# A change to a kernel

A Trainium2 kernel in raw Bass. Each change is traced through the code before it is run; then its result is given, and at the end why.

## The kernel

This version passes the check below.

~~~python
from contextlib import ExitStack
import concourse.bass as bass
from concourse import mybir
ALU = mybir.AluOpType
ACT = mybir.ActivationFunctionType
F32 = mybir.dt.float32
I32 = mybir.dt.int32
P = 128
Q = 32
TABLES = 26
F = TABLES + 1
HALF = F // 2
PAIRS = HALF * F
CH = 3
KP = PAIRS // CH
BLK = P // Q
GRP = 4
BANK = 512
def pair_order():
    rows = []
    for step in range(1, HALF + 1):
        for f in range(F):
            lo, hi = sorted((f, (f + step) % F))
            rows.append(lo * F - lo * (lo + 1) // 2 + hi - lo - 1)
    return rows
def dlrm(nc, bottom, ids, tables, w_pairs, w_bottom, b1, w2, b2, w3, out):
    B, D = bottom.shape
    N1 = w_pairs.shape[1]
    N2 = w2.shape[1]
    T = B // P
    K2 = N1 // P
    GROUPS = [range(f, min(f + GRP, F)) for f in range(0, F, GRP)]
    NG = len(GROUPS)
    QB = Q // 2
    with ExitStack() as ctx:
        def sb(name, shape, dt=F32):
            return ctx.enter_context(nc.sbuf_tensor(name, shape, dt))
        def ps(name, shape):
            return ctx.enter_context(nc.psum_tensor(name, shape, F32))
        def sem(name):
            return ctx.enter_context(nc.semaphore(name))
        idx = sb("idx", [P, T, TABLES], I32)
        rows = sb("rows", [P, T, F, D])
        ident = sb("ident", [P, P])
        emb = sb("emb", [P, T, P * F + 8])
        gram = sb("gram", [P, 2, F + HALF, Q])
        pairs = sb("pairs", [P, 2, PAIRS])
        zt = sb("zt", [P, 2, CH, P])
        h1 = sb("h1", [P, 2, N1])
        h1t = sb("h1t", [P, 2, K2, P])
        h2 = sb("h2", [P, 2, N2])
        prod = sb("prod", [P, 2, N2])
        y = sb("y", [P, T])
        w1s = sb("w1s", [P, CH + 1, N1])
        w2s = sb("w2s", [P, K2, N2])
        w3s = sb("w3s", [P, N2])
        b2s = sb("b2s", [1, N2])
        ones = sb("ones", [1, P])
        psT = [ps(f"psT{i}", [P, BANK]) for i in range(2)]
        psG = ps("psG", [P, 2, BANK])
        psA = ps("psA", [P, BANK])
        psB = ps("psB", [P, BANK])
        ids_in = sem("ids_in")
        bottom_in = sem("bottom_in")
        w1_in = sem("w1_in")
        w2_in = sem("w2_in")
        w3_in = sem("w3_in")
        rows_in = [[sem(f"rows_in_{t}_{g}") for g in range(NG)] for t in range(T)]
        ident_zero = sem("ident_zero")
        ident_ok = sem("ident_ok")
        pads_ok = sem("pads_ok")
        turned = sem("turned")
        emb_ok = sem("emb_ok")
        gram_ok = sem("gram_ok")
        gram_out = sem("gram_out")
        wrap_ok = sem("wrap_ok")
        pairs_ok = sem("pairs_ok")
        zt_ps = sem("zt_ps")
        zt_ok = sem("zt_ok")
        h1_ps = sem("h1_ps")
        h1_ok = sem("h1_ok")
        h1t_ps = sem("h1t_ps")
        h1t_ok = sem("h1t_ok")
        h2_ps = sem("h2_ps")
        h2_ok = sem("h2_ok")
        y_ok = sem("y_ok")
        y_out = sem("y_out")
        block = ctx.enter_context(nc.Block())
        @block.sync
        def _(sp):
            sp.dma_start(idx[:], ids.rearrange("(t p) f -> p t f", p=P)).then_inc(ids_in, 16)
            sp.dma_start(rows[:, :, 0, :], bottom.rearrange("(t p) d -> p t d", p=P)).then_inc(bottom_in, 16)
            sp.dma_start(w1s[0:KP, 0:CH, :], w_pairs.rearrange("(c k) n -> k c n", k=KP)).then_inc(w1_in, 16)
            sp.dma_start(w1s[:, CH, :], w_bottom).then_inc(w1_in, 16)
            sp.dma_start(w1s[KP:KP + 1, 0, :], b1.rearrange("(a n) -> a n", a=1)).then_inc(w1_in, 16)
            sp.dma_start(w2s[:], w2.rearrange("(c k) n -> k c n", k=P)).then_inc(w2_in, 16)
            sp.dma_start(b2s[:], b2.rearrange("(a n) -> a n", a=1)).then_inc(w2_in, 16)
            sp.dma_start(w3s[:], w3.rearrange("n a -> a n").to_broadcast((P, N2))).then_inc(w3_in, 16)
            for t in range(T):
                sp.wait_ge(y_ok, t + 1)
                sp.dma_start(out[t * P:(t + 1) * P, :], y[:, t:t + 1]).then_inc(y_out, 16)
            sp.wait_ge(y_out, 16 * T)
        @block.gpsimd
        def _(pool):
            nc.gpsimd.memset(ident[:], 0.0).then_inc(ident_zero, 1)
            pool.wait_ge(ident_zero, 1)
            nc.gpsimd.affine_select(out=ident[:], in_=ident[:], compare_op=ALU.not_equal, fill=1.0, base=0,
                                    pattern=[[-1, P]], channel_multiplier=1).then_inc(ident_ok, 1)
            pool.wait_ge(ids_in, 16)
            for t in range(T):
                for g, group in enumerate(GROUPS):
                    for f in group:
                        if f:
                            nc.gpsimd.indirect_dma_start(
                                rows[:, t, f, :], None, tables[f - 1],
                                bass.IndirectOffsetOnAxis(idx[:, t, f - 1:f], 0)).then_inc(rows_in[t][g], 16)
        @block.tensor
        def _(pe):
            def turn(t, g):
                n = t * NG + g
                if g == 0:
                    pe.wait_ge(bottom_in, 16)
                pe.wait_ge(rows_in[t][g], 16 * len([f for f in GROUPS[g] if f]))
                if n >= 2:
                    pe.wait_ge(emb_ok, n - 1)
                for i, f in enumerate(GROUPS[g]):
                    last = nc.tensor.transpose(psT[n % 2][:, i * P:(i + 1) * P], rows[:, t, f, :], ident[:])
                last.then_inc(turned, 1)
            def products(t):
                pe.wait_ge(emb_ok, NG * (t + 1))
                if t == 0:
                    pe.wait_ge(pads_ok, 1)
                else:
                    pe.wait_ge(gram_out, t)
                for q in range(Q):
                    for j in range(BLK):
                        at = (Q * j + q) * F
                        last = nc.tensor.matmul(
                            psG[Q * j:Q * j + Q, q // QB, (q % QB) * F:(q % QB + 1) * F],
                            emb[:, t, at:at + Q], emb[:, t, at:at + F], start=True, stop=True)
                last.then_inc(gram_ok, 1)
            def turn_pairs(t):
                pe.wait_ge(pairs_ok, t + 1)
                if t >= 1:
                    pe.wait_ge(h1t_ok, t)
                for m in range(CH):
                    last = nc.tensor.transpose(psA[0:KP, m * P:(m + 1) * P],
                                               pairs[:, t % 2, m * KP:(m + 1) * KP], ident[:])
                last.then_inc(zt_ps, 1)
            def layer1(t):
                pe.wait_ge(zt_ok, t + 1)
                if t == 0:
                    pe.wait_ge(w1_in, 48)
                else:
                    pe.wait_ge(h2_ok, t)
                bot = emb[:, t, 0:P * F].rearrange("p (b f) -> p f b", f=F)[:, 0, :]
                nc.tensor.matmul(psB[:], bot, w1s[:, CH, :], start=True, stop=False)
                for m in range(CH):
                    k = KP + (m == 0)
                    last = nc.tensor.matmul(psB[:], zt[0:k, t % 2, m, :], w1s[0:k, m, :],
                                            start=False, stop=(m == CH - 1))
                last.then_inc(h1_ps, 1)
            def turn_h1(t):
                pe.wait_ge(h1_ok, t + 1)
                for c in range(K2):
                    last = nc.tensor.transpose(psA[:, c * P:(c + 1) * P], h1[:, t % 2, c * P:(c + 1) * P], ident[:])
                last.then_inc(h1t_ps, 1)
            def layer2(t):
                pe.wait_ge(h1t_ok, t + 1)
                if t == 0:
                    pe.wait_ge(w2_in, 32)
                for c in range(K2):
                    nc.tensor.matmul(psB[:, 0:N2], h1t[:, t % 2, c, :], w2s[:, c, :], start=(c == 0), stop=False)
                nc.tensor.matmul(psB[:, 0:N2], ones[:], b2s[:], start=False, stop=True).then_inc(h2_ps, 1)
            pe.wait_ge(ident_ok, 1)
            for g in range(NG):
                turn(0, g)
            for t in range(T):
                products(t)
                stages = [turn_pairs, layer1, turn_h1, layer2]
                if t + 1 < T:
                    for g in range(NG):
                        turn(t + 1, g)
                        if g < len(stages):
                            stages[g](t)
                else:
                    for stage in stages:
                        stage(t)
        @block.scalar
        def _(act):
            def copy_emb(t, g):
                n = t * NG + g
                act.wait_ge(turned, n + 1)
                group = GROUPS[g]
                dst = emb[:, t, 0:P * F].rearrange("p (b f) -> p f b", f=F)[:, group[0]:group[-1] + 1, :]
                src = psT[n % 2][:, 0:len(group) * P].rearrange("p (f b) -> p f b", b=P)
                nc.scalar.activation(dst, src, ACT.Copy).then_inc(emb_ok, 1)
            def relu1(t):
                act.wait_ge(h1_ps, t + 1)
                if t >= 2:
                    act.wait_ge(h1t_ps, t - 1)
                nc.scalar.activation(h1[:, t % 2, :], psB[:], ACT.Relu).then_inc(h1_ok, 1)
            def relu2(t):
                act.wait_ge(h2_ps, t + 1)
                if t >= 2:
                    act.wait_ge(y_ok, t - 1)
                nc.scalar.activation(h2[:, t % 2, :], psB[:, 0:N2], ACT.Relu).then_inc(h2_ok, 1)
            for g in range(NG):
                copy_emb(0, g)
            for t in range(T):
                after = {1: relu1, 3: relu2}
                for g in range(NG):
                    if t + 1 < T:
                        copy_emb(t + 1, g)
                    if g in after:
                        after[g](t)
        @block.vector
        def _(dve):
            nc.vector.memset(ones[:], 1.0)
            nc.vector.memset(zt[:], 1.0)
            nc.vector.memset(emb[:, :, P * F:P * F + 8], 0.0).then_inc(pads_ok, 1)
            dve.wait_ge(pads_ok, 1)
            for t in range(T):
                dve.wait_ge(gram_ok, t + 1)
                if t >= 2:
                    dve.wait_ge(zt_ps, t - 1)
                src = psG[:, :, 0:QB * F].rearrange("p c (q f) -> p f c q", f=F)
                nc.vector.transpose(gram[:, t % 2, 0:F, :], src).then_inc(gram_out, 1)
                dve.wait_ge(gram_out, t + 1)
                nc.vector.tensor_copy(gram[:, t % 2, F:F + HALF, HALF + 1:F],
                                      gram[:, t % 2, 0:HALF, HALF + 1:F]).then_inc(wrap_ok, 1)
                dve.wait_ge(wrap_ok, t + 1)
                g = gram[:, t % 2]
                cyclic = bass.AP(g.tensor, g.offset + Q, [list(g.ap[0]), [Q, HALF], [Q + 1, F]])
                nc.vector.tensor_copy(pairs[:, t % 2].rearrange("p (s f) -> p s f", f=F),
                                      cyclic).then_inc(pairs_ok, 1)
                dve.wait_ge(zt_ps, t + 1)
                if t >= 2:
                    dve.wait_ge(h1_ps, t - 1)
                nc.vector.tensor_copy(zt[0:KP, t % 2].rearrange("p c b -> p (c b)"),
                                      psA[0:KP, 0:CH * P]).then_inc(zt_ok, 1)
                dve.wait_ge(h1t_ps, t + 1)
                if t >= 2:
                    dve.wait_ge(h2_ps, t - 1)
                nc.vector.tensor_copy(h1t[:, t % 2].rearrange("p c b -> p (c b)"), psA[:]).then_inc(h1t_ok, 1)
                dve.wait_ge(h2_ok, t + 1)
                if t == 0:
                    dve.wait_ge(w3_in, 16)
                nc.vector.tensor_tensor_reduce(prod[:, t % 2, :], h2[:, t % 2, :], w3s[:], 1.0, 0.0,
                                               ALU.mult, ALU.add, y[:, t:t + 1]).then_inc(y_ok, 1)
def kernel(**inputs):
    import numpy as np
    import concourse.bacc as bacc
    from concourse.bass_utils import run_bass_kernel_spmd
    nc = bacc.Bacc("TRN2", target_bir_lowering=False, num_devices=1)
    arrays = {}
    def dram(name, array):
        arrays[name] = np.ascontiguousarray(array)
        return nc.dram_tensor(name, arrays[name].shape, mybir.dt.from_np(arrays[name].dtype),
                              kind="ExternalInput").ap()
    w1 = np.asarray(inputs["W_top1"])
    pairs = pair_order()
    args = [
        dram("bottom", inputs["r_bottom_output"]),
        dram("ids", inputs["ids"]),
        [dram(f"tbl_{i}", inputs[f"tbl_{i}"]) for i in range(TABLES)],
        dram("w_pairs", w1[pairs]),
        dram("w_bottom", w1[len(pairs):]),
        dram("b_top1", inputs["b_top1"]),
        dram("w_top2", inputs["W_top2"]),
        dram("b_top2", inputs["b_top2"]),
        dram("w_top3", inputs["W_top3"]),
    ]
    batch = inputs["ids"].shape[0]
    out = nc.dram_tensor("scores", (batch, 1), F32, kind="ExternalOutput").ap()
    dlrm(nc, *args, out)
    r = run_bass_kernel_spmd(nc, [arrays], core_ids=[0])
    return r.results[0]["scores"]
~~~

## The check

Each version is built for the chip and then run in the instruction-level simulator with its race detector on. The run must end, and the outputs must be finite and agree with the reference within bounds. A version can fail by a data race, a semaphore race, a deadlock, NaN or inf, wrong values, a read of memory that it has not written, or a refusal by the build. The simulator fills memory that was never written with NaN and refuses most reads of bytes that still belong to an earlier tile.

## Change 1, to the kernel above

~~~diff
--- before.py
+++ after.py
@@ -4,34 +4,87 @@
 ALU = mybir.AluOpType
 ACT = mybir.ActivationFunctionType
 F32 = mybir.dt.float32
+F32R = mybir.dt.float32r
 I32 = mybir.dt.int32
 P = 128
 Q = 32
+BLK = P // Q
+BANK = 512
 TABLES = 26
 F = TABLES + 1
 HALF = F // 2
 PAIRS = HALF * F
 CH = 3
 KP = PAIRS // CH
-BLK = P // Q
 GRP = 4
-BANK = 512
-def pair_order():
+HOT_ROWS = 1000
+HOT_TABLES = 9
+SUB = 8
+ACT_SUB = 2
+RAW = 2
+IDS = 3
+FILL = 4
+TILE_OF = [1, 0, 2, 3]
+SLOT_OF = [1, 0, 1, 2]
+def features(heights):
+    hot = [i for i, h in enumerate(heights) if h == HOT_ROWS][:HOT_TABLES]
+    cold = [i for i in range(TABLES) if i not in hot]
+    return [0] + [i + 1 for i in cold] + [i + 1 for i in hot], 1 + len(cold)
+def pair_order(order):
     rows = []
     for step in range(1, HALF + 1):
         for f in range(F):
-            lo, hi = sorted((f, (f + step) % F))
+            lo, hi = sorted((order[f], order[(f + step) % F]))
             rows.append(lo * F - lo * (lo + 1) // 2 + hi - lo - 1)
     return rows
-def dlrm(nc, bottom, ids, tables, w_pairs, w_bottom, b1, w2, b2, w3, out):
+def work_order(hot, groups):
+    first = [("turn", 0, g) for g in range(groups)] + [("turn", 1, g) for g in range(2)]
+    order = []
+    for u in range(hot):
+        order.append(("hot", u))
+        while first and len(order) - u - 1 < (u + 1) * (groups + 2) // hot:
+            order.append(first.pop(0))
+    order += first
+    stages = [(name, 0) for name in ("products", "pairs", "layer1", "hidden", "layer2")]
+    stages += [("turn", 1, g) for g in range(2, groups)]
+    later = [(name, 1) for name in ("products", "pairs", "layer1", "hidden", "layer2")]
+    turns = [("turn", 2, g) for g in range(groups)]
+    fill = [("hot", hot + u) for u in range(hot)]
+    main = stages + later
+    for i, step in enumerate(main):
+        order.append(step)
+        while fill and (hot - len(fill)) * len(main) < (i + 1) * hot:
+            order.append(fill.pop(0))
+        if i >= len(stages) and turns:
+            order.append(turns.pop(0))
+    order += fill + turns
+    turns = [("turn", 3, g) for g in range(groups)]
+    for name in ("products", "pairs", "layer1", "hidden", "layer2"):
+        order.append((name, 2))
+        if turns:
+            order.append(turns.pop(0))
+    order += turns
+    order += [(name, 3) for name in ("products", "pairs", "layer1", "hidden", "layer2")]
+    return order
+def dlrm(nc, bottom, ids, ids_hot, tables, w_pairs, w_bottom, b1, w2, b2, w3, out):
     B, D = bottom.shape
     N1 = w_pairs.shape[1]
     N2 = w2.shape[1]
     T = B // P
+    HB = B // 2
     K2 = N1 // P
-    GROUPS = [range(f, min(f + GRP, F)) for f in range(0, F, GRP)]
+    FEATS, COLD = features([t.shape[0] for t in tables])
+    HOT = F - COLD
+    UNITS = 2 * HOT
+    GROUPS = [range(f, min(f + GRP, COLD)) for f in range(0, COLD, GRP)]
     NG = len(GROUPS)
     QB = Q // 2
+    FULL = (SUB - 1) * P
+    REST = HOT_ROWS - FULL
+    SPAN = P * F + 8
+    ORDER = work_order(HOT, NG)
+    fills = [step for step in ORDER if step[0] in ("hot", "turn")]
+    NTH = {step: n for n, step in enumerate(fills)}
     with ExitStack() as ctx:
         def sb(name, shape, dt=F32):
             return ctx.enter_context(nc.sbuf_tensor(name, shape, dt))
@@ -40,47 +93,78 @@
         def sem(name):
             return ctx.enter_context(nc.semaphore(name))
         idx = sb("idx", [P, T, TABLES], I32)
-        rows = sb("rows", [P, T, F, D])
+        bot = sb("bot", [P, T, D])
+        rows = sb("rows", [P, 2, COLD - 1, D])
         ident = sb("ident", [P, P])
-        emb = sb("emb", [P, T, P * F + 8])
-        gram = sb("gram", [P, 2, F + HALF, Q])
-        pairs = sb("pairs", [P, 2, PAIRS])
-        zt = sb("zt", [P, 2, CH, P])
-        h1 = sb("h1", [P, 2, N1])
-        h1t = sb("h1t", [P, 2, K2, P])
-        h2 = sb("h2", [P, 2, N2])
-        prod = sb("prod", [P, 2, N2])
+        emb = sb("emb", [P, 3, SPAN])
+        raw = sb("raw", [P, RAW, SUB, D])
+        hot_hi = sb("hot_hi", [P, HOT, SUB, D], F32R)
+        hot_lo = sb("hot_lo", [P, HOT, SUB, D], F32R)
+        spread = sb("spread", [P, IDS, HB], I32)
+        row_id = sb("row_id", [P, SUB])
+        row_neg = sb("row_neg", [P, SUB])
+        apart = sb("apart", [P, ACT_SUB, HB])
+        onehot = sb("onehot", [P, 2, SUB, HB], F32R)
+        gram = sb("gram", [P, F + HALF, Q])
+        pairs = sb("pairs", [P, PAIRS])
+        z_hi = sb("z_hi", [P, CH, P], F32R)
+        z_lo = sb("z_lo", [P, CH, P], F32R)
+        h1 = sb("h1", [P, N1])
+        h1_hi = sb("h1_hi", [P, K2, P], F32R)
+        h1_lo = sb("h1_lo", [P, K2, P], F32R)
+        h2 = sb("h2", [P, N2])
+        prod = sb("prod", [P, N2])
         y = sb("y", [P, T])
-        w1s = sb("w1s", [P, CH + 1, N1])
-        w2s = sb("w2s", [P, K2, N2])
+        wb = sb("wb", [P, N1])
+        w1_hi = sb("w1_hi", [P, CH, N1], F32R)
+        w1_lo = sb("w1_lo", [P, CH, N1], F32R)
+        w2_hi = sb("w2_hi", [P, K2, N2], F32R)
+        w2_lo = sb("w2_lo", [P, K2, N2], F32R)
         w3s = sb("w3s", [P, N2])
         b2s = sb("b2s", [1, N2])
         ones = sb("ones", [1, P])
-        psT = [ps(f"psT{i}", [P, BANK]) for i in range(2)]
+        w1_raw = raw[:].rearrange("p r k d -> p (r k d)")[:, 0:CH * N1]
+        w2_raw = raw[:].rearrange("p r k d -> p (r k d)")[:, 0:K2 * N2]
+        psF = [ps(f"psF{i}", [P, BANK]) for i in range(FILL)]
         psG = ps("psG", [P, 2, BANK])
         psA = ps("psA", [P, BANK])
         psB = ps("psB", [P, BANK])
         ids_in = sem("ids_in")
         bottom_in = sem("bottom_in")
+        raw_in = [sem(f"raw_in_{k}") for k in range(HOT)]
+        spread_in = [sem(f"spread_in_{i}") for i in range(IDS)]
         w1_in = sem("w1_in")
         w2_in = sem("w2_in")
+        wb_in = sem("wb_in")
         w3_in = sem("w3_in")
-        rows_in = [[sem(f"rows_in_{t}_{g}") for g in range(NG)] for t in range(T)]
+        rows_in = [[sem(f"rows_in_{s}_{g}") for g in range(NG)] for s in range(T)]
         ident_zero = sem("ident_zero")
         ident_ok = sem("ident_ok")
-        pads_ok = sem("pads_ok")
-        turned = sem("turned")
-        emb_ok = sem("emb_ok")
+        ids_ok = sem("ids_ok")
+        neg_ok = sem("neg_ok")
+        set_ok = sem("set_ok")
+        hi_ok = sem("hi_ok")
+        lo_ok = sem("lo_ok")
+        w_hi_ok = sem("w_hi_ok")
+        w_lo_ok = sem("w_lo_ok")
+        apart_ok = sem("apart_ok")
+        act_cols = sem("act_cols")
+        dve_cols = sem("dve_cols")
+        cols_used = sem("cols_used")
+        filled = sem("filled")
+        emptied = sem("emptied")
         gram_ok = sem("gram_ok")
         gram_out = sem("gram_out")
         wrap_ok = sem("wrap_ok")
         pairs_ok = sem("pairs_ok")
-        zt_ps = sem("zt_ps")
-        zt_ok = sem("zt_ok")
+        z_ps = sem("z_ps")
+        z_hi_ok = sem("z_hi_ok")
+        z_lo_ok = sem("z_lo_ok")
         h1_ps = sem("h1_ps")
         h1_ok = sem("h1_ok")
         h1t_ps = sem("h1t_ps")
-        h1t_ok = sem("h1t_ok")
+        h1_hi_ok = sem("h1_hi_ok")
+        h1_lo_ok = sem("h1_lo_ok")
         h2_ps = sem("h2_ps")
         h2_ok = sem("h2_ok")
         y_ok = sem("y_ok")
@@ -88,166 +172,319 @@
         block = ctx.enter_context(nc.Block())
         @block.sync
         def _(sp):
+            def load_table(k):
+                if k >= RAW:
+                    sp.wait_ge(lo_ok, k - RAW + 1)
+                table = tables[FEATS[COLD + k] - 1]
+                sp.dma_start(raw[:, k % RAW, 0:SUB - 1, :],
+                             table[0:FULL, :].rearrange("(p k) d -> p k d", k=SUB - 1)).then_inc(raw_in[k], 16)
+                sp.dma_start(raw[0:REST, k % RAW, SUB - 1, :], table[FULL:HOT_ROWS, :]).then_inc(raw_in[k], 16)
+            def load_ids(u):
+                if u >= IDS:
+                    sp.wait_ge(act_cols, u - IDS + 1)
+                    sp.wait_ge(dve_cols, u - IDS + 1)
+                h, k = divmod(u, HOT)
+                sp.dma_start(spread[:, u % IDS, :],
+                             ids_hot[k:k + 1, h * HB:(h + 1) * HB].to_broadcast((P, HB))).then_inc(spread_in[u % IDS], 16)
             sp.dma_start(idx[:], ids.rearrange("(t p) f -> p t f", p=P)).then_inc(ids_in, 16)
-            sp.dma_start(rows[:, :, 0, :], bottom.rearrange("(t p) d -> p t d", p=P)).then_inc(bottom_in, 16)
-            sp.dma_start(w1s[0:KP, 0:CH, :], w_pairs.rearrange("(c k) n -> k c n", k=KP)).then_inc(w1_in, 16)
-            sp.dma_start(w1s[:, CH, :], w_bottom).then_inc(w1_in, 16)
-            sp.dma_start(w1s[KP:KP + 1, 0, :], b1.rearrange("(a n) -> a n", a=1)).then_inc(w1_in, 16)
-            sp.dma_start(w2s[:], w2.rearrange("(c k) n -> k c n", k=P)).then_inc(w2_in, 16)
-            sp.dma_start(b2s[:], b2.rearrange("(a n) -> a n", a=1)).then_inc(w2_in, 16)
+            load_ids(0)
+            load_table(0)
+            load_ids(1)
+            load_table(1)
+            load_ids(2)
+            sp.dma_start(bot[:], bottom.rearrange("(t p) d -> p t d", p=P)).then_inc(bottom_in, 16)
+            for k in range(2, HOT):
+                load_table(k)
+                load_ids(k + 1)
+            sp.wait_ge(lo_ok, HOT)
+            sp.dma_start(w1_raw[0:KP, :].rearrange("p (c n) -> p c n", n=N1),
+                         w_pairs.rearrange("(c k) n -> k c n", k=KP)).then_inc(w1_in, 16)
+            sp.dma_start(w1_raw[KP:KP + 1, 0:N1], b1.rearrange("(a n) -> a n", a=1)).then_inc(w1_in, 16)
+            sp.dma_start(wb[:], w_bottom).then_inc(wb_in, 16)
+            sp.dma_start(b2s[:], b2.rearrange("(a n) -> a n", a=1)).then_inc(wb_in, 16)
             sp.dma_start(w3s[:], w3.rearrange("n a -> a n").to_broadcast((P, N2))).then_inc(w3_in, 16)
-            for t in range(T):
-                sp.wait_ge(y_ok, t + 1)
+            load_ids(HOT + 1)
+            sp.wait_ge(w_lo_ok, 1)
+            sp.dma_start(w2_raw.rearrange("p (c n) -> p c n", n=N2),
+                         w2.rearrange("(c k) n -> k c n", k=P)).then_inc(w2_in, 16)
+            for u in range(HOT + 2, UNITS):
+                load_ids(u)
+            for s in range(T):
+                t = TILE_OF[s]
+                sp.wait_ge(y_ok, s + 1)
                 sp.dma_start(out[t * P:(t + 1) * P, :], y[:, t:t + 1]).then_inc(y_out, 16)
             sp.wait_ge(y_out, 16 * T)
         @block.gpsimd
         def _(pool):
+            nc.gpsimd.iota(row_id[:, 0:SUB - 1], [[1, SUB - 1]], base=0, channel_multiplier=SUB - 1,
+                           allow_small_or_imprecise_dtypes=True).then_inc(ids_ok, 1)
+            nc.gpsimd.iota(row_id[:, SUB - 1:SUB], [[1, 1]], base=FULL, channel_multiplier=1,
+                           allow_small_or_imprecise_dtypes=True).then_inc(ids_ok, 1)
             nc.gpsimd.memset(ident[:], 0.0).then_inc(ident_zero, 1)
             pool.wait_ge(ident_zero, 1)
             nc.gpsimd.affine_select(out=ident[:], in_=ident[:], compare_op=ALU.not_equal, fill=1.0, base=0,
                                     pattern=[[-1, P]], channel_multiplier=1).then_inc(ident_ok, 1)
             pool.wait_ge(ids_in, 16)
-            for t in range(T):
+            for s in range(T):
                 for g, group in enumerate(GROUPS):
+                    if s >= 2:
+                        pool.wait_ge(filled, NTH["turn", s - 2, g] + 1)
                     for f in group:
                         if f:
+                            table = FEATS[f] - 1
                             nc.gpsimd.indirect_dma_start(
-                                rows[:, t, f, :], None, tables[f - 1],
-                                bass.IndirectOffsetOnAxis(idx[:, t, f - 1:f], 0)).then_inc(rows_in[t][g], 16)
+                                rows[:, s % 2, f - 1, :], None, tables[table],
+                                bass.IndirectOffsetOnAxis(idx[:, TILE_OF[s], table:table + 1], 0)
+                            ).then_inc(rows_in[s][g], 16)
         @block.tensor
         def _(pe):
-            def turn(t, g):
-                n = t * NG + g
-                if g == 0:
-                    pe.wait_ge(bottom_in, 16)
-                pe.wait_ge(rows_in[t][g], 16 * len([f for f in GROUPS[g] if f]))
-                if n >= 2:
-                    pe.wait_ge(emb_ok, n - 1)
-                for i, f in enumerate(GROUPS[g]):
-                    last = nc.tensor.transpose(psT[n % 2][:, i * P:(i + 1) * P], rows[:, t, f, :], ident[:])
-                last.then_inc(turned, 1)
-            def products(t):
-                pe.wait_ge(emb_ok, NG * (t + 1))
-                if t == 0:
-                    pe.wait_ge(pads_ok, 1)
-                else:
-                    pe.wait_ge(gram_out, t)
-                for q in range(Q):
-                    for j in range(BLK):
-                        at = (Q * j + q) * F
-                        last = nc.tensor.matmul(
-                            psG[Q * j:Q * j + Q, q // QB, (q % QB) * F:(q % QB + 1) * F],
-                            emb[:, t, at:at + Q], emb[:, t, at:at + F], start=True, stop=True)
-                last.then_inc(gram_ok, 1)
-            def turn_pairs(t):
-                pe.wait_ge(pairs_ok, t + 1)
-                if t >= 1:
-                    pe.wait_ge(h1t_ok, t)
-                for m in range(CH):
-                    last = nc.tensor.transpose(psA[0:KP, m * P:(m + 1) * P],
-                                               pairs[:, t % 2, m * KP:(m + 1) * KP], ident[:])
-                last.then_inc(zt_ps, 1)
-            def layer1(t):
-                pe.wait_ge(zt_ok, t + 1)
-                if t == 0:
-                    pe.wait_ge(w1_in, 48)
-                else:
-                    pe.wait_ge(h2_ok, t)
-                bot = emb[:, t, 0:P * F].rearrange("p (b f) -> p f b", f=F)[:, 0, :]
-                nc.tensor.matmul(psB[:], bot, w1s[:, CH, :], start=True, stop=False)
-                for m in range(CH):
-                    k = KP + (m == 0)
-                    last = nc.tensor.matmul(psB[:], zt[0:k, t % 2, m, :], w1s[0:k, m, :],
-                                            start=False, stop=(m == CH - 1))
-                last.then_inc(h1_ps, 1)
-            def turn_h1(t):
-                pe.wait_ge(h1_ok, t + 1)
-                for c in range(K2):
-                    last = nc.tensor.transpose(psA[:, c * P:(c + 1) * P], h1[:, t % 2, c * P:(c + 1) * P], ident[:])
-                last.then_inc(h1t_ps, 1)
-            def layer2(t):
-                pe.wait_ge(h1t_ok, t + 1)
-                if t == 0:
-                    pe.wait_ge(w2_in, 32)
-                for c in range(K2):
-                    nc.tensor.matmul(psB[:, 0:N2], h1t[:, t % 2, c, :], w2s[:, c, :], start=(c == 0), stop=False)
-                nc.tensor.matmul(psB[:, 0:N2], ones[:], b2s[:], start=False, stop=True).then_inc(h2_ps, 1)
+            def split_product(dst, parts, start, stop):
+                (a_hi, a_lo), (b_hi, b_lo) = parts
+                nc.tensor.matmul(dst, a_hi, b_hi, start=start, stop=False)
+                nc.tensor.matmul(dst, a_hi, b_lo, start=False, stop=False)
+                return nc.tensor.matmul(dst, a_lo, b_hi, start=False, stop=stop)
             pe.wait_ge(ident_ok, 1)
-            for g in range(NG):
-                turn(0, g)
-            for t in range(T):
-                products(t)
-                stages = [turn_pairs, layer1, turn_h1, layer2]
-                if t + 1 < T:
-                    for g in range(NG):
-                        turn(t + 1, g)
-                        if g < len(stages):
-                            stages[g](t)
-                else:
-                    for stage in stages:
-                        stage(t)
+            for step in ORDER:
+                name, s = step[0], step[1]
+                if name in ("hot", "turn"):
+                    n = NTH[step]
+                    if n >= FILL:
+                        pe.wait_ge(emptied, n - FILL + 1)
+                if name == "hot":
+                    u = s
+                    h, k = divmod(u, HOT)
+                    if h == 0:
+                        pe.wait_ge(hi_ok, k + 1)
+                        pe.wait_ge(lo_ok, k + 1)
+                    pe.wait_ge(act_cols, u + 1)
+                    pe.wait_ge(dve_cols, u + 1)
+                    for b in range(SUB):
+                        kr = P if b < SUB - 1 else REST
+                        for part in (hot_hi, hot_lo):
+                            last = nc.tensor.matmul(psF[n % FILL][:, 0:HB], part[0:kr, k, b, :],
+                                                    onehot[0:kr, u % 2, b, :],
+                                                    start=(b == 0 and part is hot_hi),
+                                                    stop=(b == SUB - 1 and part is hot_lo))
+                    last.then_inc(filled, 1)
+                elif name == "turn":
+                    g = step[2]
+                    if g == 0:
+                        pe.wait_ge(bottom_in, 16)
+                    pe.wait_ge(rows_in[s][g], 16 * len([f for f in GROUPS[g] if f]))
+                    for i, f in enumerate(GROUPS[g]):
+                        src = rows[:, s % 2, f - 1, :] if f else bot[:, TILE_OF[s], :]
+                        last = nc.tensor.transpose(psF[n % FILL][:, i * P:(i + 1) * P], src, ident[:])
+                    last.then_inc(filled, 1)
+                elif name == "products":
+                    pe.wait_ge(emptied, max(NTH["turn", s, NG - 1], NTH["hot", HOT * (1 + s // 2) - 1]) + 1)
+                    pe.wait_ge(set_ok, 1)
+                    if s >= 1:
+                        pe.wait_ge(gram_out, s)
+                    slot = SLOT_OF[s]
+                    for q in range(Q):
+                        for j in range(BLK):
+                            at = (Q * j + q) * F
+                            last = nc.tensor.matmul(
+                                psG[Q * j:Q * j + Q, q // QB, (q % QB) * F:(q % QB + 1) * F],
+                                emb[:, slot, at:at + Q], emb[:, slot, at:at + F], start=True, stop=True)
+                    last.then_inc(gram_ok, 1)
+                elif name == "pairs":
+                    pe.wait_ge(pairs_ok, s + 1)
+                    if s >= 1:
+                        pe.wait_ge(h1_lo_ok, s)
+                    for m in range(CH):
+                        last = nc.tensor.transpose(psA[0:KP, m * P:(m + 1) * P],
+                                                   pairs[:, m * KP:(m + 1) * KP], ident[:])
+                    last.then_inc(z_ps, 1)
+                elif name == "layer1":
+                    pe.wait_ge(z_hi_ok, s + 1)
+                    pe.wait_ge(z_lo_ok, s + 1)
+                    if s == 0:
+                        pe.wait_ge(w_hi_ok, 1)
+                        pe.wait_ge(w_lo_ok, 1)
+                        pe.wait_ge(wb_in, 32)
+                    else:
+                        pe.wait_ge(h2_ok, s)
+                    x = emb[:, SLOT_OF[s], 0:P * F].rearrange("p (b f) -> p f b", f=F)[:, 0, :]
+                    nc.tensor.matmul(psB[:], x, wb[:], start=True, stop=False)
+                    for m in range(CH):
+                        kr = KP + (m == 0)
+                        last = split_product(psB[:], ((z_hi[0:kr, m, :], z_lo[0:kr, m, :]),
+                                                      (w1_hi[0:kr, m, :], w1_lo[0:kr, m, :])),
+                                             False, m == CH - 1)
+                    last.then_inc(h1_ps, 1)
+                elif name == "hidden":
+                    pe.wait_ge(h1_ok, s + 1)
+                    for c in range(K2):
+                        last = nc.tensor.transpose(psA[:, c * P:(c + 1) * P], h1[:, c * P:(c + 1) * P], ident[:])
+                    last.then_inc(h1t_ps, 1)
+                elif name == "layer2":
+                    if s == 0:
+                        pe.wait_ge(w_hi_ok, 2)
+                        pe.wait_ge(w_lo_ok, 2)
+                    nc.tensor.matmul(psB[:, 0:N2], ones[:], b2s[:], start=True, stop=False)
+                    pe.wait_ge(h1_hi_ok, s + 1)
+                    pe.wait_ge(h1_lo_ok, s + 1)
+                    for c in range(K2):
+                        last = split_product(psB[:, 0:N2], ((h1_hi[:, c, :], h1_lo[:, c, :]),
+                                                            (w2_hi[:, c, :], w2_lo[:, c, :])),
+                                             False, c == K2 - 1)
+                    last.then_inc(h2_ps, 1)
         @block.scalar
         def _(act):
-            def copy_emb(t, g):
-                n = t * NG + g
-                act.wait_ge(turned, n + 1)
-                group = GROUPS[g]
-                dst = emb[:, t, 0:P * F].rearrange("p (b f) -> p f b", f=F)[:, group[0]:group[-1] + 1, :]
-                src = psT[n % 2][:, 0:len(group) * P].rearrange("p (f b) -> p f b", b=P)
-                nc.scalar.activation(dst, src, ACT.Copy).then_inc(emb_ok, 1)
-            def relu1(t):
-                act.wait_ge(h1_ps, t + 1)
-                if t >= 2:
-                    act.wait_ge(h1t_ps, t - 1)
-                nc.scalar.activation(h1[:, t % 2, :], psB[:], ACT.Relu).then_inc(h1_ok, 1)
-            def relu2(t):
-                act.wait_ge(h2_ps, t + 1)
-                if t >= 2:
-                    act.wait_ge(y_ok, t - 1)
-                nc.scalar.activation(h2[:, t % 2, :], psB[:, 0:N2], ACT.Relu).then_inc(h2_ok, 1)
-            for g in range(NG):
-                copy_emb(0, g)
-            for t in range(T):
-                after = {1: relu1, 3: relu2}
-                for g in range(NG):
-                    if t + 1 < T:
-                        copy_emb(t + 1, g)
-                    if g in after:
-                        after[g](t)
+            def table_hi(k):
+                act.wait_ge(raw_in[k], 32)
+                nc.scalar.activation(hot_hi[:, k, 0:SUB - 1, :], raw[:, k % RAW, 0:SUB - 1, :], ACT.Copy)
+                nc.scalar.activation(hot_hi[0:REST, k, SUB - 1, :], raw[0:REST, k % RAW, SUB - 1, :],
+                                     ACT.Copy).then_inc(hi_ok, 1)
+            def columns(u):
+                act.wait_ge(spread_in[u % IDS], 16 * (u // IDS + 1))
+                for b in range(ACT_SUB):
+                    last = nc.scalar.activation(apart[:, b, :], spread[:, u % IDS, :], ACT.Abs,
+                                                bias=row_neg[:, b:b + 1])
+                last.then_inc(apart_ok, 1)
+                act.wait_ge(apart_ok, u + 1)
+                if u >= 2:
+                    act.wait_ge(cols_used, u - 1)
+                nc.scalar.activation(onehot[:, u % 2, 0:ACT_SUB, :], apart[:], ACT.Relu,
+                                     bias=1.0, scale=-1.0).then_inc(act_cols, 1)
+            act.wait_ge(neg_ok, 1)
+            columns(0)
+            table_hi(0)
+            for step in ORDER:
+                name, s = step[0], step[1]
+                if name in ("hot", "turn"):
+                    if name == "hot" and s + 1 < UNITS:
+                        if s + 1 < HOT:
+                            table_hi(s + 1)
+                        columns(s + 1)
+                    n = NTH[step]
+                    act.wait_ge(filled, n + 1)
+                if name == "hot":
+                    h, k = divmod(s, HOT)
+                    if h == 1:
+                        act.wait_ge(gram_ok, 1)
+                    dst = emb[:, h:h + 2, 0:P * F].rearrange("p t (b f) -> p f t b", f=F)[:, COLD + k]
+                    src = psF[n % FILL][:, 0:HB].rearrange("p (t b) -> p t b", b=P)
+                    nc.scalar.activation(dst, src, ACT.Copy).then_inc(emptied, 1)
+                elif name == "turn":
+                    group = GROUPS[step[2]]
+                    if s == 2:
+                        act.wait_ge(gram_ok, 1)
+                    dst = emb[:, SLOT_OF[s], 0:P * F].rearrange("p (b f) -> p f b", f=F)
+                    src = psF[n % FILL][:, 0:len(group) * P].rearrange("p (f b) -> p f b", b=P)
+                    nc.scalar.activation(dst[:, group[0]:group[-1] + 1, :], src, ACT.Copy).then_inc(emptied, 1)
+                elif name == "products" and s == 0:
+                    act.wait_ge(set_ok, 1)
+                    act.wait_ge(w1_in, 32)
+                    nc.scalar.activation(w1_hi[0:KP, :, :].rearrange("p c n -> p (c n)"), w1_raw[0:KP, :], ACT.Copy)
+                    nc.scalar.activation(w1_hi[KP - KP % Q:KP + 1, 0, :], w1_raw[KP - KP % Q:KP + 1, 0:N1],
+                                         ACT.Copy).then_inc(w_hi_ok, 1)
+                elif name == "pairs":
+                    act.wait_ge(z_ps, s + 1)
+                    if s >= 1:
+                        act.wait_ge(h1_ps, s)
+                    nc.scalar.activation(z_hi[0:KP].rearrange("p c b -> p (c b)"), psA[0:KP, 0:CH * P],
+                                         ACT.Copy).then_inc(z_hi_ok, 1)
+                    if s == 0:
+                        act.wait_ge(w2_in, 16)
+                        nc.scalar.activation(w2_hi[:].rearrange("p c n -> p (c n)"), w2_raw,
+                                             ACT.Copy).then_inc(w_hi_ok, 1)
+                elif name == "layer1":
+                    act.wait_ge(h1_ps, s + 1)
+                    if s >= 1:
+                        act.wait_ge(h1t_ps, s)
+                    nc.scalar.activation(h1[:], psB[:], ACT.Relu).then_inc(h1_ok, 1)
+                elif name == "hidden":
+                    act.wait_ge(h1t_ps, s + 1)
+                    if s >= 1:
+                        act.wait_ge(h2_ps, s)
+                    nc.scalar.activation(h1_hi[:].rearrange("p c b -> p (c b)"), psA[:], ACT.Copy).then_inc(h1_hi_ok, 1)
+                elif name == "layer2":
+                    act.wait_ge(h2_ps, s + 1)
+                    if s >= 1:
+                        act.wait_ge(y_ok, s)
+                    nc.scalar.activation(h2[:], psB[:, 0:N2], ACT.Relu).then_inc(h2_ok, 1)
         @block.vector
         def _(dve):
+            def table_lo(k):
+                dve.wait_ge(hi_ok, k + 1)
+                nc.vector.tensor_tensor(hot_lo[:, k, 0:SUB - 1, :], raw[:, k % RAW, 0:SUB - 1, :],
+                                        hot_hi[:, k, 0:SUB - 1, :].bitcast(F32), ALU.subtract)
+                nc.vector.tensor_tensor(hot_lo[0:REST, k, SUB - 1, :], raw[0:REST, k % RAW, SUB - 1, :],
+                                        hot_hi[0:REST, k, SUB - 1, :].bitcast(F32), ALU.subtract).then_inc(lo_ok, 1)
+            def columns(u):
+                dve.wait_ge(spread_in[u % IDS], 16 * (u // IDS + 1))
+                if u >= 2:
+                    dve.wait_ge(cols_used, u - 1)
+                own = SUB - ACT_SUB
+                src = spread[:, u % IDS, :]
+                row = row_id[:, ACT_SUB:SUB]
+                nc.vector.tensor_tensor(onehot[:, u % 2, ACT_SUB:SUB, :],
+                                        bass.AP(src.tensor, src.offset, [list(src.ap[0]), [0, own], [1, HB]]),
+                                        bass.AP(row.tensor, row.offset, [list(row.ap[0]), [1, own], [0, HB]]),
+                                        ALU.is_equal).then_inc(dve_cols, 1)
+            dve.wait_ge(ids_ok, 2)
+            nc.vector.tensor_scalar(row_neg[:], row_id[:], -1.0, None, ALU.mult).then_inc(neg_ok, 1)
+            columns(0)
             nc.vector.memset(ones[:], 1.0)
-            nc.vector.memset(zt[:], 1.0)
-            nc.vector.memset(emb[:, :, P * F:P * F + 8], 0.0).then_inc(pads_ok, 1)
-            dve.wait_ge(pads_ok, 1)
-            for t in range(T):
-                dve.wait_ge(gram_ok, t + 1)
-                if t >= 2:
-                    dve.wait_ge(zt_ps, t - 1)
-                src = psG[:, :, 0:QB * F].rearrange("p c (q f) -> p f c q", f=F)
-                nc.vector.transpose(gram[:, t % 2, 0:F, :], src).then_inc(gram_out, 1)
-                dve.wait_ge(gram_out, t + 1)
-                nc.vector.tensor_copy(gram[:, t % 2, F:F + HALF, HALF + 1:F],
-                                      gram[:, t % 2, 0:HALF, HALF + 1:F]).then_inc(wrap_ok, 1)
-                dve.wait_ge(wrap_ok, t + 1)
-                g = gram[:, t % 2]
-                cyclic = bass.AP(g.tensor, g.offset + Q, [list(g.ap[0]), [Q, HALF], [Q + 1, F]])
-                nc.vector.tensor_copy(pairs[:, t % 2].rearrange("p (s f) -> p s f", f=F),
-                                      cyclic).then_inc(pairs_ok, 1)
-                dve.wait_ge(zt_ps, t + 1)
-                if t >= 2:
-                    dve.wait_ge(h1_ps, t - 1)
-                nc.vector.tensor_copy(zt[0:KP, t % 2].rearrange("p c b -> p (c b)"),
-                                      psA[0:KP, 0:CH * P]).then_inc(zt_ok, 1)
-                dve.wait_ge(h1t_ps, t + 1)
-                if t >= 2:
-                    dve.wait_ge(h2_ps, t - 1)
-                nc.vector.tensor_copy(h1t[:, t % 2].rearrange("p c b -> p (c b)"), psA[:]).then_inc(h1t_ok, 1)
-                dve.wait_ge(h2_ok, t + 1)
-                if t == 0:
-                    dve.wait_ge(w3_in, 16)
-                nc.vector.tensor_tensor_reduce(prod[:, t % 2, :], h2[:, t % 2, :], w3s[:], 1.0, 0.0,
-                                               ALU.mult, ALU.add, y[:, t:t + 1]).then_inc(y_ok, 1)
+            nc.vector.memset(z_hi[:], 1.0)
+            nc.vector.memset(z_lo[:], 0.0)
+            nc.vector.memset(emb[:, :, P * F:SPAN], 0.0).then_inc(set_ok, 1)
+            table_lo(0)
+            for step in ORDER:
+                name, s = step[0], step[1]
+                if name == "hot" and s + 1 < UNITS:
+                    columns(s + 1)
+                    if s + 1 < HOT:
+                        table_lo(s + 1)
+                elif name == "products":
+                    if s == 0:
+                        dve.wait_ge(w_hi_ok, 1)
+                        nc.vector.tensor_tensor(w1_lo[0:KP, :, :].rearrange("p c n -> p (c n)"), w1_raw[0:KP, :],
+                                                w1_hi[0:KP, :, :].rearrange("p c n -> p (c n)").bitcast(F32),
+                                                ALU.subtract)
+                        nc.vector.tensor_tensor(w1_lo[KP - KP % Q:KP + 1, 0, :], w1_raw[KP - KP % Q:KP + 1, 0:N1],
+                                                w1_hi[KP - KP % Q:KP + 1, 0, :].bitcast(F32),
+                                                ALU.subtract).then_inc(w_lo_ok, 1)
+                    dve.wait_ge(gram_ok, s + 1)
+                    src = psG[:, :, 0:QB * F].rearrange("p c (q f) -> p f c q", f=F)
+                    nc.vector.transpose(gram[:, 0:F, :], src).then_inc(gram_out, 1)
+                    dve.wait_ge(gram_out, s + 1)
+                    nc.vector.tensor_copy(gram[:, F:F + HALF, HALF + 1:F],
+                                          gram[:, 0:HALF, HALF + 1:F]).then_inc(wrap_ok, 1)
+                    dve.wait_ge(wrap_ok, s + 1)
+                    if s >= 1:
+                        dve.wait_ge(z_ps, s)
+                    g = gram[:]
+                    cyclic = bass.AP(g.tensor, g.offset + Q, [list(g.ap[0]), [Q, HALF], [Q + 1, F]])
+                    nc.vector.tensor_copy(pairs[:].rearrange("p (s f) -> p s f", f=F), cyclic).then_inc(pairs_ok, 1)
+                elif name == "pairs":
+                    dve.wait_ge(z_hi_ok, s + 1)
+                    if s >= 1:
+                        dve.wait_ge(h1_ps, s)
+                    nc.vector.tensor_tensor(z_lo[0:KP].rearrange("p c b -> p (c b)"), psA[0:KP, 0:CH * P],
+                                            z_hi[0:KP].rearrange("p c b -> p (c b)").bitcast(F32),
+                                            ALU.subtract).then_inc(z_lo_ok, 1)
+                    if s == 0:
+                        dve.wait_ge(w_hi_ok, 2)
+                        nc.vector.tensor_tensor(w2_lo[:].rearrange("p c n -> p (c n)"), w2_raw,
+                                                w2_hi[:].rearrange("p c n -> p (c n)").bitcast(F32),
+                                                ALU.subtract).then_inc(w_lo_ok, 1)
+                elif name == "hidden":
+                    dve.wait_ge(h1_hi_ok, s + 1)
+                    if s >= 1:
+                        dve.wait_ge(h2_ps, s)
+                    nc.vector.tensor_tensor(h1_lo[:].rearrange("p c b -> p (c b)"), psA[:],
+                                            h1_hi[:].rearrange("p c b -> p (c b)").bitcast(F32),
+                                            ALU.subtract).then_inc(h1_lo_ok, 1)
+                elif name == "layer2":
+                    dve.wait_ge(h2_ok, s + 1)
+                    if s == 0:
+                        dve.wait_ge(w3_in, 16)
+                    t = TILE_OF[s]
+                    nc.vector.tensor_tensor_reduce(prod[:], h2[:], w3s[:], 1.0, 0.0,
+                                                   ALU.mult, ALU.add, y[:, t:t + 1]).then_inc(y_ok, 1)
 def kernel(**inputs):
     import numpy as np
     import concourse.bacc as bacc
@@ -258,21 +495,22 @@
         arrays[name] = np.ascontiguousarray(array)
         return nc.dram_tensor(name, arrays[name].shape, mybir.dt.from_np(arrays[name].dtype),
                               kind="ExternalInput").ap()
+    order, cold = features([inputs[f"tbl_{i}"].shape[0] for i in range(TABLES)])
     w1 = np.asarray(inputs["W_top1"])
-    pairs = pair_order()
+    ids = np.asarray(inputs["ids"])
     args = [
         dram("bottom", inputs["r_bottom_output"]),
-        dram("ids", inputs["ids"]),
+        dram("ids", ids),
+        dram("ids_hot", ids[:, [f - 1 for f in order[cold:]]].T),
         [dram(f"tbl_{i}", inputs[f"tbl_{i}"]) for i in range(TABLES)],
-        dram("w_pairs", w1[pairs]),
-        dram("w_bottom", w1[len(pairs):]),
+        dram("w_pairs", w1[pair_order(order)]),
+        dram("w_bottom", w1[PAIRS:]),
         dram("b_top1", inputs["b_top1"]),
         dram("w_top2", inputs["W_top2"]),
         dram("b_top2", inputs["b_top2"]),
         dram("w_top3", inputs["W_top3"]),
     ]
-    batch = inputs["ids"].shape[0]
-    out = nc.dram_tensor("scores", (batch, 1), F32, kind="ExternalOutput").ap()
+    out = nc.dram_tensor("scores", (ids.shape[0], 1), F32, kind="ExternalOutput").ap()
     dlrm(nc, *args, out)
     r = run_bass_kernel_spmd(nc, [arrays], core_ids=[0])
     return r.results[0]["scores"]
~~~

### Trace

1. The hunks, in order.
   - Constants and helpers: HOT_TABLES=9, SUB=8, ACT_SUB=2, RAW=2, IDS=3, FILL=4, `features`, `work_order`.
   - Shapes: UNITS, COLD, ORDER, NTH.
   - Buffers: raw, hot_hi/hot_lo, spread, row_id/row_neg, apart, onehot and hi/lo splits are new. rows and emb are re-slotted; gram, pairs and h1 lose their second buffer.
   - PSUM: psF of four banks replaces psT of two; psG, psA and psB stay.
   - Semaphores: raw_in, spread_in, act_cols, dve_cols, cols_used, filled, emptied and others are added; turned, emb_ok, pads_ok and zt_ok go.
   - Sync: paced table and id loads.
   - Pool: iotas, and gathers paced by filled.
   - Tensor, scalar, vector: each walks ORDER.
   - Host: feature order and ids_hot.

2. Sizes. TILE_OF has four entries, so T=4, B=512, HB=256. D=128 from the full-partition transposes, and K2=4, N1=512 from `psA[:]` feeding the h1 split. With nine tables of 1000 rows, HOT=9, COLD=18, NG=5, UNITS=18. PSUM is 4+2+1+1=8 banks, exactly full. N2 is not printed. Taking N2=256, the per-partition SBUF bytes are:
   - idx 416, bot 2048, rows 17408, ident 512, emb 41568: 61952.
   - raw 8192, hot_hi and hot_lo 73728, spread 3072, row_id and row_neg 64, apart 2048, onehot 16384: 103488, running 165440.
   - gram 5120, pairs 1404, z 3072, h1 with its halves 6144, h2 and prod 2048, y 16: 17804, running 183244.
   - wb 2048, w1 halves 12288, w2 halves 8192, w3s 1024, b2s 1024, ones 512: 25088, total 208332.

   The Trainium skill's SBUF page leaves about 208 KiB usable. It fits by about 4,500 bytes under that N2, before any alignment padding.

3. Is the order sound? For u=0, `(u+1)*7//9` is 0, so nothing follows ("hot",0). For u=1 it is 1, so ("turn",0,0) follows ("hot",1). ORDER starts hot 0, hot 1, turn(0,0), hot 2. Fill numbers are 0, 1, 2, 3, one psF bank each; the first reuse wait comes at n=4.

4. Legality of early operands. REST=1000-896=104, so the last sub-table uses partitions 0 to 103 in the load, both splits and the matmul. The two-input subtractions start on partition 0 for both inputs. The w1 bias row is handled from `KP - KP % Q` = 96 with both inputs there. Hot matmuls write 256 fp32 columns, inside one bank. The Pool touches only SBUF. The hi and lo operands are all written as F32R. Nothing illegal is visible.

5. First data reads. ACT's bias row_neg comes from DVE after `dve.wait_ge(ids_ok, 2)`, two Pool iotas; ACT waits `neg_ok`. spread is awaited at 16*(u//IDS+1): unit 0 at 16, unit 3 at 32 on the same semaphore. Could loads 0 and 3 mix? `load_ids(3)` waits for act_cols>=1 and dve_cols>=1, which both follow the wait for 16, so no. raw_in[k] gets two DMAs and is awaited at 32. The second use of raw slot 0 waits for lo_ok>=1, and lo_ok follows hi_ok by `dve.wait_ge(hi_ok, k + 1)`. These close.

6. ACT's apart is a single buffer. Its Abs writes are followed by `act.wait_ge(apart_ok, u + 1)` before the Relu read. The next unit's Abs comes later on the same queue, after the previous Relu. The skill's PSUM page calls ScalarE strict FIFO; with copies between them, no early overwrite of unread bytes is visible, though FIFO issue alone is not a completion guarantee.

7. onehot has two slots, `u % 2`. Unit 2 overwrites slot 0, which the matmuls of hot 0 read. The guard on both writers is `if u >= 2:` with `act.wait_ge(cols_used, u - 1)` and `dve.wait_ge(cols_used, u - 1)`, so unit 2 needs 1. Who raises cols_used? The right place is the hot branch of the tensor block; its last line is `last.then_inc(filled, 1)`. The turn branch also raises only filled. ACT's columns raises apart_ok and act_cols; DVE's raises dve_cols; sync raises DMA semaphores and Pool raises ids, ident and rows ones. The declaration `cols_used = sem("cols_used")` and the two waits are its only appearances. No increment exists.

8. Could the wait be satisfied otherwise? The passing code has no such name, so no unchanged line outside the hunks raises it. Unit 2 is reached since UNITS=18 and the scalar loop calls `columns(s + 1)` at hot 1. The value stays 0 and the wait wants 1.

9. The run up to the stall.
   - ACT: columns(0), table_hi(0); at hot 0 table_hi(1), columns(1), wait filled>=1, copy, emptied=1; at hot 1 table_hi(2), then columns(2). The two Abs run, apart_ok reaches 3, and ACT stops at cols_used>=1.
   - DVE: columns(0), memsets, table_lo(0); at hot 0 columns(1), table_lo(1); at hot 1 columns(2) stops at the same wait, before table_lo(2). lo_ok stays 2, dve_cols stays 2.
   - PE: hot 0 and hot 1 have act_cols and dve_cols of 1 and 2, and hi_ok and lo_ok of 1 and 2. turn(0,0) runs once its rows arrive. hot 2 passes hi_ok>=3 but stops at lo_ok>=3.
   - SP: load_table(2) passes at lo_ok>=1, load_table(3) at lo_ok>=2, and load_table(4) stops at lo_ok>=3.
   - Pool: tiles s=0 and 1 gather freely; s=2 waits `filled` at NTH["turn",0,0]+1 = 3, which is met, then stops at group 1, whose turn never runs.

   All five engines are blocked or waiting on a blocked one.

10. Is a race met before that? Before the stall, onehot slots 0 and 1 are each written once, psF banks 0 to 2 once, and raw reuse is guarded. ACT's hot copy writes feature columns of emb while DVE's memset writes only the pad columns past P*F. No unordered pair is visible. The split copies of w1 and w2 and the reuse of the single-buffered gram, pairs and z lie beyond the stall and are not reached.

11. Weighing. The missing increment of cols_used is certain on every schedule and stops the run at unit 2. A space refusal remains possible only if N2 or padding exceeds the estimate of step 2, and a race report on same-engine reuse is less likely. The forecast is a hang, with ACT and DVE waiting for cols_used for ever.

Verdict before the run: it deadlocks (chance of passing: 2 in 100).

### Result

The version was refused by the build.

~~~text
AssertionError: memset: ap has dtype dt.float32r, which MEMSET cannot write (the compiler back end fails NEFF generation with NCC_IXCG864, an ISA check); memset a float32 bitcast of the access pattern instead, ap.bitcast(dt.float32), which fills it with the constant's float32 bits (a float32r matmul truncates the low 12 mantissa bits of whatever the tile holds)
  line 514, in kernel: dlrm(nc, *args, out)
  line 408, in dlrm: @block.vector
  line 431, in _: nc.vector.memset(z_hi[:], 1.0)
~~~

## Trying a fix

The message refuses `nc.vector.memset(z_hi[:], 1.0)`, at its line 431, because MEMSET cannot write float32r. Change 1 declares `z_hi` and `z_lo` as F32R and replaces the fp32 memset of `zt` by memsets of both. The `z_lo` memset on the next line has the same fault. Both fills must stay: row KP of chunk 0 holds 1.0 in `z_hi` and 0.0 in `z_lo` for the bias. An F32 bitcast writes the same bytes, and both constants have zero low 12 mantissa bits. The build stopped before the hang of steps 7 to 9: nothing raises `cols_used`. That is mended too. The last matmul of hot u - 2 already raises `filled` to NTH["hot", u - 2] + 1, so both writers of `onehot` can wait for that count.

~~~diff
--- before.py
+++ after.py
@@ -151,5 +151,4 @@
         act_cols = sem("act_cols")
         dve_cols = sem("dve_cols")
-        cols_used = sem("cols_used")
         filled = sem("filled")
         emptied = sem("emptied")
@@ -346,5 +345,5 @@
                 act.wait_ge(apart_ok, u + 1)
                 if u >= 2:
-                    act.wait_ge(cols_used, u - 1)
+                    act.wait_ge(filled, NTH["hot", u - 2] + 1)
                 nc.scalar.activation(onehot[:, u % 2, 0:ACT_SUB, :], apart[:], ACT.Relu,
                                      bias=1.0, scale=-1.0).then_inc(act_cols, 1)
@@ -417,5 +416,5 @@
                 dve.wait_ge(spread_in[u % IDS], 16 * (u // IDS + 1))
                 if u >= 2:
-                    dve.wait_ge(cols_used, u - 1)
+                    dve.wait_ge(filled, NTH["hot", u - 2] + 1)
                 own = SUB - ACT_SUB
                 src = spread[:, u % IDS, :]
@@ -429,6 +428,6 @@
             columns(0)
             nc.vector.memset(ones[:], 1.0)
-            nc.vector.memset(z_hi[:], 1.0)
-            nc.vector.memset(z_lo[:], 0.0)
+            nc.vector.memset(z_hi[:].bitcast(F32), 1.0)
+            nc.vector.memset(z_lo[:].bitcast(F32), 0.0)
             nc.vector.memset(emb[:, :, P * F:SPAN], 0.0).then_inc(set_ok, 1)
             table_lo(0)
~~~

The bitcasts give MEMSET a dtype it can write. The waits on `filled` name work whose columns both writers produced earlier, so they add no cycle, and only the tensor engine raises that count. Remaining risks are the overlapping same-engine writes of `w1_hi` and `w1_lo`, the reuse of `apart` on queue order alone, a detector that takes strided `emb` accesses as whole ranges, and the space total, which rests on an unprinted N2. A pass is somewhat more likely than not. Chance of passing: 66 in 100.

The patched version failed with a data race.

~~~text
RaceCondition: Single-core race (core 0)
WRITE(apart) without proper synchronization with prior op READ(apart) which is Activation instruction #3, but this WRITE is only synchronized with Activation instructions through #2.
Prior Instruction I-1528 : ACT Activation wait:S[apart_ok]>=1 out=[dt.float32r@onehot_set:[[4096, 128], [1, 512]]] in=[dt.float32@apart_set:[[512, 128], [1, 512]], 1, -1, 0] func=ActivationFunctionType.Relu  update:S[act_cols]++1
Current Instruction I-1536 : ACT Activation wait:S[spread_in_1]>=16 out=[dt.float32@apart_set:[[512, 128], [1, 256]]] in=[dt.int32@spread_set+256:[[768, 128], [1, 256]], dt.float32@row_neg_set:[[8, 128], [1, 1]], 1, 0] func=ActivationFunctionType.Abs 
~~~

### A second try, on top of the first

The first faults no longer show: the build passed, and a race they had hidden appears. Relu I-1528 of columns(0) reads all 512 elements per partition of `apart`, and Abs I-1536 of columns(1) overwrites 256 of them. Both run on ACT, but `apart_ok` at 1 covers only the Abs pair through #2, not the Relu, #3. Step 6 relied on issue order. The Relu of unit u - 1 raises `act_cols` to u, so the next Abs must wait for that count. The w1 splits make the same slip: each engine writes partitions 96 to 116 of chunk 0 twice with no wait between. One instruction can take chunk 0 over KP + 1 = 118 partitions, the bias row included, and another the remaining chunks over KP, so nothing overlaps.

~~~diff
--- before.py
+++ after.py
@@ -339,4 +339,6 @@
             def columns(u):
                 act.wait_ge(spread_in[u % IDS], 16 * (u // IDS + 1))
+                if u >= 1:
+                    act.wait_ge(act_cols, u)
                 for b in range(ACT_SUB):
                     last = nc.scalar.activation(apart[:, b, :], spread[:, u % IDS, :], ACT.Abs,
@@ -377,6 +379,7 @@
                     act.wait_ge(set_ok, 1)
                     act.wait_ge(w1_in, 32)
-                    nc.scalar.activation(w1_hi[0:KP, :, :].rearrange("p c n -> p (c n)"), w1_raw[0:KP, :], ACT.Copy)
-                    nc.scalar.activation(w1_hi[KP - KP % Q:KP + 1, 0, :], w1_raw[KP - KP % Q:KP + 1, 0:N1],
+                    nc.scalar.activation(w1_hi[0:KP, 1:CH, :].rearrange("p c n -> p (c n)"),
+                                         w1_raw[0:KP, N1:CH * N1], ACT.Copy)
+                    nc.scalar.activation(w1_hi[0:KP + 1, 0, :], w1_raw[0:KP + 1, 0:N1],
                                          ACT.Copy).then_inc(w_hi_ok, 1)
                 elif name == "pairs":
@@ -441,9 +444,10 @@
                     if s == 0:
                         dve.wait_ge(w_hi_ok, 1)
-                        nc.vector.tensor_tensor(w1_lo[0:KP, :, :].rearrange("p c n -> p (c n)"), w1_raw[0:KP, :],
-                                                w1_hi[0:KP, :, :].rearrange("p c n -> p (c n)").bitcast(F32),
+                        nc.vector.tensor_tensor(w1_lo[0:KP, 1:CH, :].rearrange("p c n -> p (c n)"),
+                                                w1_raw[0:KP, N1:CH * N1],
+                                                w1_hi[0:KP, 1:CH, :].rearrange("p c n -> p (c n)").bitcast(F32),
                                                 ALU.subtract)
-                        nc.vector.tensor_tensor(w1_lo[KP - KP % Q:KP + 1, 0, :], w1_raw[KP - KP % Q:KP + 1, 0:N1],
-                                                w1_hi[KP - KP % Q:KP + 1, 0, :].bitcast(F32),
+                        nc.vector.tensor_tensor(w1_lo[0:KP + 1, 0, :], w1_raw[0:KP + 1, 0:N1],
+                                                w1_hi[0:KP + 1, 0, :].bitcast(F32),
                                                 ALU.subtract).then_inc(w_lo_ok, 1)
                     dve.wait_ge(gram_ok, s + 1)
~~~

Each Abs now follows the completed Relu of the unit before. The awaited count comes from an earlier instruction of the same queue, so no cycle arises. The w1 halves are written once each, from rows that the two loads fill, and the last instruction of each pair still raises its semaphore. Other reuses on one engine pass through a wait on a later engine. An unseen race or wrong values past this point remain possible, but a pass is likely. Chance of passing: 80 in 100.

The patched version passed the check.

The run confirms the patched version as a whole in the simulator; it was not run on a chip. The bitcasts cure the refusal for the check, the `filled` waits replace counts that nothing raised, and the `act_cols` wait orders the reuse of `apart`. That wait gives up any overlap of one unit's Relu with the next unit's Abs. The w1 overlap is not quite the same slip as the one on `apart`: it is a write over a write of the same values, not a write over bytes that an earlier instruction reads. No run tested the w1 hunks alone, so whether they were needed is not proven. No part of the change is lost.

## Why change 1 failed

The deciding rule comes from the build's own message: MEMSET may not write float32r and is to fill a float32 bitcast. The earlier `zt` took the default `dt=F32`, which protected its memset.

The second run showed another rule. Between two compute instructions of one engine, a write over bytes that only the earlier one reads needs, for the race detector, a wait that covers the earlier one's completion, directly or through another engine, or an explicit drain. A wait on an instruction before the reader does not serve. The earlier kernel had no `apart`. It reused `gram` on the vector engine behind `dve.wait_ge(zt_ps, t - 1)`, which follows the last reader of that half through `pairs_ok`.

A third rule, which no run tested alone, is that a semaphore wait needs some instruction that raises the count. The earlier kernel raised each count that it waited for, while change 1 declared `cols_used` and raised it nowhere.

On a chip. The build refuses this version, so no program exists and nothing reaches a chip.

The trace in hindsight. Step 4 went wrong. It closed with "Nothing illegal is visible" after noting that the hi and lo operands are written as F32R, but it never set the instructions that write them beside that dtype. Step 9 then passed over "memsets" as if they were accepted. The kernel's own `.bitcast(F32)` on subtraction inputs hinted that the dtype needs care.

The hang of steps 7 to 9 is real in the printed code, but the build ended first and the first try mended it, so it was not run. Step 11 ranked it above a build refusal and considered only space as a refusal.

Step 10's "No unordered pair is visible" was refuted by the first try's run, which reported the pair on `apart`. Both accesses come before the predicted stall. Step 6 had left that pair to the queue, although it noted that FIFO issue is no completion guarantee.

To carry over. When a change gives a tile the dtype float32r, check every instruction that writes the tile, its memset included, for whether it may write that dtype. Put such a build refusal ahead of any hang found by tracing the run. For a single buffer reused on one engine, look for a wait that covers its last reader.
